# A change to a kernel

A Trainium2 kernel in raw Bass. Each change is traced through the code before it is run; then its result is given, and at the end why.

## The inputs

The reference program's inputs, by name, type and shape:

~~~text
x: float32 [12500, 32]
src: int32 [200000]
dst: int32 [200000]
edge_attr_16: float32 [200000, 16]
edge_attr_32: float32 [200000, 32]
L0_gnn_w: float32 [4, 32, 32]
L0_gnn_fc_w: float32 [1, 64]
L0_gnn_fc_b: float32 [1]
L0_gnn_bias: float32 [32]
L1_gnn_W1: float32 [32, 16]
L1_gnn_b1: float32 [16]
L1_gnn_W2: float32 [16, 32]
L1_gnn_b2: float32 [32]
L1_gnn_W3: float32 [32, 16]
L1_gnn_b3: float32 [16]
L1_gnn_W4: float32 [16, 32]
L1_gnn_b4: float32 [32]
L2_gnn_W1: float32 [80, 56]
L2_gnn_b1: float32 [56]
L2_gnn_W2: float32 [56, 32]
L2_gnn_b2: float32 [32]
L3_gnn_g: float32 [1, 32]
~~~

## The kernel

This version passes the check below. Parts that the changes do not touch are left out, as marked.

~~~python
import concourse.bass as bass
from concourse import mybir
from contextlib import ExitStack
f32 = mybir.dt.float32
bf16 = mybir.dt.bfloat16
i32 = mybir.dt.int32
ALU = mybir.AluOpType
ACT = mybir.ActivationFunctionType
AX = mybir.AxisListType
P = 128
N, E, F, HEADS, HID = 12500, 200000, 32, 4, 16
ATTR, MID = 16, 56
NJ = 100
NP_REAL = N // NJ
T = 1600
EP_REAL = E // T
# ... lines 17 to 22 stand in the diff
MAGIC = 12582912.0
W_DS = 2 + ATTR + F
# ... lines 25 to 34 stand in the diff
    def sb(self, ctx, name, shape, dt=f32):
        self.n += 1
        return ctx.enter_context(self.nc.sbuf_tensor(f"{name}_{self.n}", shape, dt))
    def ps(self, ctx, name, shape, dt=f32):
        self.n += 1
        return ctx.enter_context(self.nc.psum_tensor(f"{name}_{self.n}", shape, dt))
    def sem(self, ctx, name):
# ... lines 42 to 48 left out
    def release(self, key):
        self.nc.clear_and_free_semaphores(self.owned.pop(key))
        self.nc.all_engine_barrier()
    def dram(self, name, shape, dt=f32):
        return self.nc.dram_tensor(name, shape, dt, kind="Internal").ap()
    def setup(self, ctx):
        nc, a = self.nc, self.a
        sb = lambda name, shape, dt=f32: self.sb(ctx, name, shape, dt)
        self.irow = sb("irow", [P, P])
        self.ipart = sb("ipart", [P, 1])
        self.inode = sb("inode", [P, NJ])
        self.irow_b = sb("irow_b", [P, P], bf16)
# ... lines 61 to 66 left out
        self.zero = sb("zero", [P, T // 2])
        self.edge = sb("edge", [P, T + 2 * CH, 2])
        self.z_x = self.dram("z_x", (E_PAD + N_PAD, W_XA))
        self.z_e = self.dram("z_e", (E_PAD + N_PAD, 2 * HEADS))
        self.z_2 = self.dram("z_2", (E_PAD + N_PAD, F))
        self.s_v = self.dram("s_v", (E_PAD + 1, W_V))
        self.s_m = self.dram("s_m", (E_PAD + 1, HEADS))
        self.s_1 = self.dram("s_1", (E_PAD + 1, HID))
# ... lines 75 to 81 stand in the diff
            @block.gpsimd
            def _(pool):
                nc.gpsimd.iota(self.irow[:], [[1, P]], base=0, channel_multiplier=0,
# ... lines 85 to 91 left out
            def _(v):
# ... lines 93 to 99 left out
                nc.vector.tensor_scalar(self.ident[:], self.irow[:], self.ipart[:, 0:1], None, ALU.is_equal)
                nc.vector.tensor_scalar(self.tri[:], self.irow[:], self.ipart[:, 0:1], None, ALU.is_gt)
                nc.vector.tensor_scalar(self.ident_b[:], self.irow[:], self.ipart[:, 0:1], None, ALU.is_equal)
# ... lines 103 to 128 stand in the diff
        with ExitStack() as c:
            H = self.sb(c, "H", [P, CH, NJ])
# ... lines 131 to 142 stand in the diff
            @block.vector
            def _(v):
                key = self.edge[:, :, which]
# ... lines 146 to 149 left out
                nc.vector.tensor_scalar(kp[:], kp[:], MAGIC, MAGIC, ALU.add, ALU.subtract)
                v.drain().then_inc(s_dig, 1)
                nc.vector.scalar_tensor_tensor(kj[:], kp[:], -float(NJ), key, ALU.mult, ALU.add)
# ... lines 153 to 164 stand in the diff
                            v.drain().then_inc(s_add, 1)
                    v.drain()
                v.wait_ge(s_mm, NIT * NS + 2)
                nc.vector.tensor_tensor(H[:], H[:], Hp[:, 1, :, 0:NJ], ALU.add)
# ... lines 169 to 175 left out
                v.drain().then_inc(s_rs, 1)
                v.wait_ge(s_pre, 1)
# ... lines 178 to 197 left out
            def _(pool):
                pool.wait_ge(s_dig, 1)
                with pool.Fori(0, NIT) as i:
                    hold(pool, s_mm, i * NS + 2, tick)
                    nc.gpsimd.tensor_copy(kbp[:], kp[:, bass.ds(i * 2 * TB, 2 * TB)]).then_inc(s_kp, 1)
# ... lines 203 to 211 stand in the diff
                pe.sem_inc(s_mm, 1)
                pe.sem_inc(s_add, 1)
                with pe.Fori(0, NIT) as i:
# ... lines 215 to 220 stand in the diff
                            mm = nc.tensor.matmul(Hp[:, s // GS, k, 0:NJ], ohp[:, s % 2, k, :], ohj[:, s % 2, k, 0:NJ],
                                                  start=(s % GS == 0 and k % 4 == 0), stop=(s % GS == GS - 1),
                                                  skip_group_check=True)
# ... lines 224 to 230 stand in the diff
            pay = self.sb(c, "pay", [P, 2, TB, W])
            pos = self.sb(c, "pos", [P, 2, TB], i32)
            kb = self.sb(c, "kb", [P, 2, 2 * TB + 2 * CH])
            ohp = self.sb(c, "ohp", [P, 4, CH, P], bf16)
            ohj = self.sb(c, "ohj", [P, 4, CH, P], bf16)
# ... lines 236 to 242 stand in the diff
            pD = self.ps(c, "pD", [P, CH, P])
            pG = self.ps(c, "pG", [P, CH, P])
            names = ("s_oh", "s_T", "s_cp", "s_S", "s_L", "s_G", "s_C", "s_D", "s_pos", "tick", "s_pre")
            s_oh, s_T, s_cp, s_S, s_L, s_G, s_C, s_D, s_pos, tick, s_prep = (self.sem(c, n) for n in names)
            s_ld = [self.sem(c, "s_ld") for _ in range(2)]
# ... lines 248 to 255 stand in the diff
            @block.vector
            def _(v):
                def onehots(s, buf):
                    for k in range(CH):
                        t = s * CH + k
# ... lines 261 to 266 stand in the diff
                v.drain().then_inc(s_prep, 1)
# ... lines 268 to 296 stand in the diff
                    nc.scalar.copy(ohTb[:, buf], pT[:])
                    nc.scalar.copy(ohT[:, buf], pT[:]).then_inc(s_cp, 1)
                for n in range(2):
                    act.wait_ge(s_T, n + 1)
# ... lines 301 to 306 stand in the diff
            def _(pe):
                def turn(buf):
# ... lines 309 to 340 left out
            def _(pool):
                with pool.Fori(0, NIT) as i:
                    for s in range(NS):
# ... lines 344 to 347 left out
                        for k in range(CH):
                            t = (s % STEPS) * CH + k
                            nc.gpsimd.indirect_dma_start(target[:, :], bass.IndirectOffsetOnAxis(pos[:, h, t:t + 1], 0),
                                                         pay[:, h, t, :], None).then_inc(s_sc[h], 16)
                for h in range(2):
                    pool.wait_ge(s_sc[h], NIT * TB * 16)
            @block.sync
# ... lines 355 to 365 stand in the diff
        a16 = a["edge_attr_16"].rearrange("(p t) f -> p t f", t=T)
        a32 = a["edge_attr_32"].rearrange("(p t) f -> p t f", t=T)
        dsv = self.ds.rearrange("(p t) w -> p t w", t=T)
        with ExitStack() as c:
            digits = [self.sb(c, n, [P, T + 2 * CH]) for n in ("kp", "kj")]
            C = self.sb(c, "C", [P, CH, NJ])
# ... lines 372 to 378 stand in the diff
                    for lo, hi in SPLITS:
# ... lines 380 to 391 stand in the diff
        with ExitStack() as c:
            prev, last, n = (self.sb(c, k, [P, 1]) for k in ("prev", "lastk", "n"))
            lt = self.sb(c, "lt", [P, T])
            pn = self.ps(c, "pn", [P, 1])
            s_a, s_b, s_n, s_m = (self.sem(c, k) for k in ("s_a", "s_b", "s_n", "s_m"))
            block = c.enter_context(nc.Block())
            @block.vector
            def _(v):
                key = self.edge[:, 0:T, 0]
# ... lines 401 to 404 left out
                v.wait_ge(s_b, 16)
# ... lines 406 to 409 left out
                v.wait_ge(s_m, 1)
                nc.vector.tensor_copy(falls[:], pn[:])
            @block.tensor
            def _(pe):
                pe.wait_ge(s_n, 1)
                nc.tensor.matmul(pn[:], self.ones[:], n[:], start=True, stop=True).then_inc(s_m, 1)
            @block.sync
            def _(sp):
# ... lines 418 to 425 stand in the diff
                    act.dma_start(pads[:, k * piece:(k + 1) * piece], self.zero[:, 0:piece]).then_inc(self.s_lay, 16)
                act.wait_ge(self.s_lay, 48)
                with nc.allow_non_contiguous_dma(reason="key columns"):
                    act.dma_start(dsv[:, :, 0:2], self.edge[:, 0:T, :]).then_inc(self.s_lay, 16)
                for lo, hi in SPLITS:
                    act.dma_start(dsv[lo:hi, :, 2:2 + ATTR], a16[lo:hi]).then_inc(self.s_lay, 16)
                    act.dma_start(dsv[lo:hi, :, 2 + ATTR:W_DS], a32[lo:hi]).then_inc(self.s_lay, 16)
# ... lines 433 to 436 left out
            def _(sp):
                sp.wait_ge(self.s_lay, 16 * 8)
    def order_tiles(self, ctx):
        return {
            "cont": self.sb(ctx, "cont", [P, T]),
# ... lines 442 to 446 left out
    def order(self, ctx, key, o=None):
        nc = self.nc
        o = o or self.order_tiles(ctx)
        with ExitStack() as c:
# ... lines 451 to 456 left out
            s_a, s_b, s_w, s_m = (self.sem(c, n_) for n_ in ("s_a", "s_b", "s_w", "s_m"))
            block = c.enter_context(nc.Block())
            @block.sync
            def _(sp):
                sp.wait_ge(s_a, 1)
                sp.dma_start(prev[1:P, :], last[0:P - 1, :]).then_inc(s_b, 16)
                sp.wait_ge(s_b, 16)
            @block.tensor
            def _(pe):
                pe.wait_ge(s_w, 1)
                nc.tensor.matmul(pw[:], wb[:], self.ident[:], start=True, stop=True).then_inc(s_m, 1)
# ... lines 468 to 474 left out
                nc.vector.tensor_tensor(o["cont"][:, 1:T], eq[:, 1:T], eq[:, 0:T - 1], ALU.is_equal)
                v.wait_ge(s_b, 16)
                nc.vector.tensor_tensor(o["cont"][:, 0:1], eq[:, 0:1], prev[:], ALU.is_equal)
# ... lines 478 to 490 left out
                nc.vector.tensor_tensor(whole[:], whole[:], o["cont"][:, 0:1], ALU.mult)
# ... lines 492 to 509 left out
            carry = self.sb(c, "carry", [P, W])
            row = self.sb(c, "row", [P, W])
# ... lines 512 to 516 left out
            def _(pe):
                for k, (lo, hi) in enumerate(groups):
                    if k:
                        pe.wait_ge(s_d, k)
                    nc.tensor.transpose(pt[0:hi - lo, :], tail[:, lo:hi], self.ident[:]).then_inc(s_t, 1)
                    pe.wait_ge(s_s, k + 1)
                    nc.tensor.transpose(pb[:, 0:hi - lo], sT[0:hi - lo, 0:P], self.ident[0:hi - lo, 0:hi - lo]).then_inc(s_b, 1)
# ... lines 524 to 541 left out
            def _(pool):
                nc.gpsimd.indirect_dma_start(row[:], None, s[:, :], bass.IndirectOffsetOnAxis(o["fix"][:, 0:1], 0)).then_inc(s_g, 16)
                pool.wait_ge(s_r, 1)
                nc.gpsimd.indirect_dma_start(s[:, :], bass.IndirectOffsetOnAxis(o["fix"][:, 0:1], 0), row[:], None).then_inc(s_o, 16)
                pool.wait_ge(s_o, 16)
# ... lines 547 to 552 left out
            def _(pool):
                for j in range(NJ):
                    nc.gpsimd.indirect_dma_start(out[:, j, :], None, s[:, :], bass.IndirectOffsetOnAxis(idx[:, j:j + 1], 0)).then_inc(s_g, 16)
                pool.wait_ge(s_g, 16 * NJ)
    def spread(self, z, idx, rows, table=None):
# ... lines 558 to 570 left out
            def _(sp):
                if table is not None:
                    sp.dma_start(table.rearrange("(p j) f -> p j f", j=NJ), rows[:]).then_inc(s_t, 16)
                    sp.wait_ge(s_t, 16)
# ... lines 575 to 580 left out
            def _(pool):
                nc.gpsimd.indirect_dma_start(out[:], None, table[:, :], bass.IndirectOffsetOnAxis(idx, 0)).then_inc(s_g, 16)
                pool.wait_ge(s_g, 16)
# ... lines 584 to 606 left out
            def _(act):
                for g in range(G):
                    act.wait_ge(s_t, g + 1)
                    if g >= 2:
                        act.wait_ge(s_m, g - 1)
                    nc.scalar.copy(xT[0:J * K, g % 2, :], pt[g % 2][0:J * K, :]).then_inc(s_c, 1)
            @block.vector
            def _(v):
                for g in range(G):
                    v.wait_ge(s_m, g + 1)
                    post(v, g, po[g % 2])
                    v.drain().then_inc(s_p, 1)
# ... lines 619 to 622 left out
            s_z, s_l = self.sem(c, "s_z"), self.sem(c, "s_l")
            block = c.enter_context(nc.Block())
            @block.vector
            def _(v):
                nc.vector.memset(wd[:], 0.0)
                v.drain().then_inc(s_z, 1)
            @block.sync
            def _(sp):
                sp.wait_ge(s_z, 1)
                for j in range(J):
                    sp.dma_start(wd[j * K:(j + 1) * K, j * M:(j + 1) * M], w).then_inc(s_l, 16)
                sp.wait_ge(s_l, 16 * J)
        return wd[0:J * K, :]
    def row_of(self, ctx, b, n, J=1):
        nc = self.nc
        t = self.sb(ctx, "bias", [P, J, n])
        with ExitStack() as c:
            s_l = self.sem(c, "s_l")
            block = c.enter_context(nc.Block())
            @block.sync
            def _(sp):
                for j in range(J):
                    sp.dma_start(t[:, j, :], b.rearrange("(o n) -> o n", o=1).to_broadcast([P, n])).then_inc(s_l, 16)
                sp.wait_ge(s_l, 16 * J)
        return t
    def norm(self, y):
        nc = self.nc
        with ExitStack() as c:
            m, q = self.sb(c, "m", [P, NJ]), self.sb(c, "q", [P, NJ])
            sq = self.sb(c, "sq", [P, NJ, F])
            s_v, s_q = self.sem(c, "s_v"), self.sem(c, "s_q")
# ... lines 654 to 656 left out
            def _(v):
# ... lines 658 to 668 left out
                v.drain().then_inc(s_v, 1)
# ... lines 670 to 674 left out
            def _(act):
                act.wait_ge(s_v, 1)
                nc.scalar.activation(q[:], q[:], ACT.Sqrt).then_inc(s_q, 1)
    def dst_order(self, ctx):
# ... lines 679 to 695 stand in the diff
    def attention(self, d, first_d):
        nc, a = self.nc, self.a
        with ExitStack() as top:
# ... lines 699 to 701 left out
            digits = [self.sb(sorting, n, [P, T + 2 * CH]) for n in ("kp", "kj")]
            C = self.sb(sorting, "C", [P, CH, NJ])
            self.csr(sorting, digits, 1, C, first_s, last_s)
            self.ss = self.dram("ss", (E_PAD, W_SS))
            xa_d = self.dram("xa_d", (N_PAD, W_XA))
            with ExitStack() as c:
# ... lines 708 to 714 left out
                with ExitStack() as cc:
                    s_l, s_u, s_d = (self.sem(cc, n) for n in ("s_l", "s_u", "s_d"))
                    block = cc.enter_context(nc.Block())
                    @block.sync
                    def _(sp):
                        sp.dma_start(w_s[:], a["L0_gnn_w"].rearrange("h f o -> f h o")).then_inc(s_l, 16)
                        sp.dma_start(fc[:], a["L0_gnn_fc_w"].to_broadcast([F, 2 * F])).then_inc(s_l, 16)
                        sp.dma_start(fcb[:], a["L0_gnn_fc_b"].rearrange("(o n) -> o n", o=1).to_broadcast([P, 1])).then_inc(s_l, 16)
                        sp.wait_ge(s_u, 1)
                        for j in range(4):
                            sp.dma_start(ud[j * F:(j + 1) * F, j * 8:(j + 1) * 8], u[:]).then_inc(s_d, 16)
                        sp.wait_ge(s_d, 64)
                    @block.vector
                    def _(v):
                        nc.vector.memset(ud[:], 0.0)
                        v.wait_ge(s_l, 48)
# ... lines 731 to 736 left out
                def post(v, g, po):
                    o = po[:].rearrange("p (j m) -> p j m", j=4)
                    nc.vector.tensor_scalar(ab[:, 4 * g:4 * g + 4, 0:HEADS], o[:, :, 0:HEADS], fcb[:, 0:1], None, ALU.add)
                    nc.vector.tensor_copy(xa[:, 4 * g:4 * g + 4, 0:HEADS], o[:, :, HEADS:2 * HEADS])
                self.dense(self.x, 4, F, 2 * HEADS, ud[:], post)
# ... lines 742 to 771 stand in the diff
            key0 = self.sb(o_ctx, "key0", [P, 1], i32)
            s = self.order_tiles(o_ctx)
            with ExitStack() as c:
                ka = self.sb(c, "ka", [P, T, 1 + HEADS])
                s_l = self.sem(c, "s_l")
                with ExitStack() as cc:
                    block = cc.enter_context(nc.Block())
                    @block.sync
                    def _(sp):
                        sp.dma_start(ka[:], ssv[:, :, 0:1 + HEADS]).then_inc(s_l, 16)
                        sp.wait_ge(s_l, 16)
                    @block.vector
                    def _(v):
                        v.wait_ge(s_l, 16)
                        nc.vector.tensor_copy(key0[:], ka[:, 0:1, 0])
                self.order(None, ka[:, :, 0], s)
                with ExitStack() as cc:
                    s_v, s_o = self.sem(cc, "s_v"), self.sem(cc, "s_o")
                    block = cc.enter_context(nc.Block())
                    @block.vector
                    def _(v):
                        for k in range(HEADS):
                            nc.vector.tensor_tensor_scan(ka[:, :, 1 + k], s["contm"][:], ka[:, :, 1 + k], -BIG, ALU.min, ALU.max)
                        v.drain().then_inc(s_v, 1)
                    @block.sync
                    def _(sp):
                        sp.wait_ge(s_v, 1)
                        sp.dma_start(self.s_m[0:E_PAD].rearrange("(p t) w -> p t w", t=T), ka[:, :, 1:1 + HEADS]).then_inc(s_o, 16)
                        sp.wait_ge(s_o, 16)
# ... lines 801 to 808 left out
                    def _(v):
                        nc.vector.tensor_tensor(mx[:], mx[:], ab[:, :, 0:HEADS], ALU.add)
                        v.drain()
                        nc.vector.scalar_tensor_tensor(ab[:, :, HEADS:], mx[:], 0.2, mx[:], ALU.mult, ALU.max)
                self.spread(self.z_e, first_s, ab, e_d)
            tail = self.sb(o_ctx, "tail", [P, W_V])
            self.attention_edges(s, tail, key0, e_d, ssv)
            self.join(s, tail, W_V, self.s_v, False)
            with ExitStack() as c:
                r = self.sb(c, "r", [P, NJ, W_V])
                self.fetch(self.s_v, last_s, r)
                self.attention_nodes(r)
    def attention_edges(self, s, tail, key0, e_d, ssv):
# ... lines 822 to 896 stand in the diff
        with ExitStack() as c:
            w = self.sb(c, "w0", [HF, F])
            y = self.sb(c, "y", [P, NJ, F])
            bias = self.row_of(c, a["L0_gnn_bias"], F)
            d0 = self.sb(c, "d0", [P, NJ, HEADS])
            with ExitStack() as cc:
                s_l = self.sem(cc, "s_l")
                block = cc.enter_context(nc.Block())
                @block.sync
                def _(sp):
                    sp.dma_start(w[:], a["L0_gnn_w"].rearrange("h f o -> (h f) o")).then_inc(s_l, 16)
                @block.vector
                def _(v):
# ... lines 910 to 919 left out
                    for k in range(HEADS):
                        at = r[:, :, k * F:(k + 1) * F]
# ... lines 922 to 929 left out
    def gather_sum(self, d, y_d, s_dram, tail):
        nc = self.nc
        sv = s_dram[0:E_PAD].rearrange("(p t) w -> p t w", t=T)
        with ExitStack() as c:
            buf = self.sb(c, "buf", [P, 2, TB, HID])
            idx = self.sb(c, "idx", [P, 2, TB], i32)
            cb = self.sb(c, "cb", [P, 2, TB])
            s_g = [self.sem(c, "s_g") for _ in range(2)]
            s_st = [self.sem(c, "s_st") for _ in range(2)]
# ... lines 939 to 942 left out
            def _(act):
                with act.Fori(0, NIT) as i:
                    for h in range(2):
                        hold(act, s_free[h], i + 1, tick)
                        nc.scalar.copy(idx[:, h, :], self.src_i[:, bass.ds((i * 2 + h) * TB, TB)]).then_inc(s_i, 1)
# ... lines 948 to 960 left out
                        nc.vector.tensor_copy(cb[:, h, :], d["cont"][:, bass.ds((i * 2 + h) * TB, TB)])
# ... lines 962 to 983 left out
            tail = self.sb(c, "tail", [P, HID])
# ... lines 985 to 1003 left out
                    def _(v):
                        nc.vector.tensor_tensor(h[:], h[:], y[:], ALU.add)
                        v.drain()
                        nc.vector.tensor_tensor(h[:], h[:], b_in[:].to_broadcast([P, NJ, HID]), ALU.add)
                        v.drain()
                        nc.vector.tensor_scalar(h[:], h[:], 0.0, None, ALU.max)
# ... lines 1010 to 1029 left out
            tail = self.sb(top, "tail", [P, F])
# ... lines 1031 to 1039 left out
                V = self.sb(c, "V", [P, 2, TB, F])
                idx = self.sb(c, "idx", [P, 2, TB], i32)
                cb = self.sb(c, "cb", [P, 2, 2, TB])
# ... lines 1043 to 1050 left out
                    s_m, s_l = self.sem(cc, "s_m"), self.sem(cc, "s_l")
                    block = cc.enter_context(nc.Block())
                    @block.vector
                    def _(v):
                        nc.vector.memset(w1[:], 0.0)
                        nc.vector.memset(b1[:], 1.0)
                        nc.vector.memset(tail[:], -BIG)
                        v.drain().then_inc(s_m, 1)
# ... lines 1059 to 1068 left out
                s_ld = [self.sem(c, "s_ld") for _ in range(2)]
                s_st = [self.sem(c, "s_st") for _ in range(2)]
# ... lines 1071 to 1076 left out
                    def load(i, h):
                        at = bass.ds((i * 2 + h) * TB, TB)
                        sp.dma_start(et[:, h, :, F:2 * F], z[:, at, :]).then_inc(s_ld[h], 16)
                        sp.dma_start(et[:, h, :, 2 * F:D], dsv[:, at, 2:2 + ATTR]).then_inc(s_ld[h], 16)
                    def store(i, h):
                        sp.dma_start(sv[:, bass.ds((i * 2 + h) * TB, TB), :], V[:, h]).then_inc(s_st[h], 16)
# ... lines 1083 to 1108 left out
                        nc.vector.tensor_copy(cb[:, h, 0, :], d["cont"][:, bass.ds((i * 2 + h) * TB, TB)])
# ... lines 1110 to 1186 left out
                    def _(v):
                        nc.vector.tensor_tensor(y[:], y[:], self.x[:], ALU.max)
                        v.drain()
                        nc.vector.tensor_tensor(y[:], y[:], self.x[:], ALU.add)
# ... lines 1191 to 1198 left out
                def _(v):
                    nc.vector.tensor_tensor(y[:], self.x[:], self.edge_sum[:], ALU.add)
# ... lines 1201 to 1204 left out
            def _(sp):
                for lo, hi in SPLITS:
                    sp.dma_start(self.out.rearrange("(p j) f -> p j f", j=NJ)[lo:hi], self.x[lo:hi]).then_inc(s_o, 16)
                sp.wait_ge(s_o, 32)
# ... lines 1209 to 1237 left out
~~~

## The check

Each version is built for the chip and then run in the instruction-level simulator with its race detector on. The run must end, and the outputs must be finite and agree with the reference within bounds. A version can fail by a data race, a semaphore race, a deadlock, NaN or inf, wrong values, a read of memory that it has not written, or a refusal by the build. The simulator fills memory that was never written with NaN and refuses most reads of bytes that still belong to an earlier tile.

## Change 1, to the kernel above

~~~diff
--- before.py
+++ after.py
@@ -17,6 +17,7 @@
 N_PAD, E_PAD = P * NJ, P * T
 TB = 32
 NIT = T // (2 * TB)
+LAST = NIT - 1
 CH = 8
 STEPS = TB // CH
 BIG = 3.4e38
@@ -25,10 +26,51 @@
 W_XA = HEADS + F
 W_SS = 1 + W_XA + F
 W_V = HEADS * F + HEADS + F
+BY_POOL, BY_ACT = 2, 3
+POOL_HEADS = 2
+TBA = 50
 SPLITS = ((0, 112), (112, 125))
 def hold(eng, sem, value, tick):
     eng.wait_ge(sem, value)
-    eng.sem_inc(tick, 1)
+    if not isinstance(value, int):
+        eng.sem_inc(tick, 1)
+class SpreadFill:
+    def __init__(self, b, c, d, z, table):
+        self.b, self.d, self.z = b, d, z
+        self.zt = b.sb(c, "zt", [P, 2, TB, W_XA])
+        self.carry = b.sb(c, "carry", [P, W_XA])
+        self.cb = b.sb(c, "cb", [P, TB])
+        b.first_rows(table, b.key0_i[:, 0:1], self.carry)
+        self.s_z = [b.sem(c, "s_zl") for _ in range(2)]
+        self.s_f, self.s_d, self.tick = (b.sem(c, n) for n in ("s_f", "s_d", "tick"))
+    def load(self, sp, i, h):
+        sp.dma_start(self.zt[:, h], self.z[:, bass.ds((i * 2 + h) * TB, TB), :]).then_inc(self.s_z[h], 16)
+    def free(self, sp, i, h):
+        hold(sp, self.s_d, i * 2 + h + 1, self.tick)
+    def columns(self, v, i, h, lo, hi):
+        nc = self.b.nc
+        if lo == 0:
+            hold(v, self.s_z[h], (i + 1) * 16, self.tick)
+            v.drain()
+            nc.vector.tensor_copy(self.cb[:], self.d["cont"][:, bass.ds((i * 2 + h) * TB, TB)])
+            v.drain()
+        for f in range(lo, hi):
+            nc.vector.tensor_tensor_scan(self.zt[:, h, :, f], self.cb[:], self.zt[:, h, :, f], self.carry[:, f:f + 1], ALU.mult, ALU.add)
+        if hi == W_XA:
+            v.drain()
+            nc.vector.tensor_copy(self.carry[:], self.zt[:, h, TB - 1, :]).then_inc(self.s_f, 1)
+    def first(self, v):
+        self.columns(v, 0, 0, 0, W_XA)
+    def scan(self, v, i, s):
+        n = W_XA // STEPS
+        h, k = s // STEPS, s % STEPS
+        if h == 0:
+            self.columns(v, i, 1, k * n, (k + 1) * n)
+        else:
+            self.columns(v, i + 1, 0, k * n, (k + 1) * n)
+    def deliver(self, act, i, h, pay):
+        hold(act, self.s_f, i * 2 + h + 1, self.tick)
+        self.b.nc.scalar.copy(pay[:, h, :, 1:1 + W_XA], self.zt[:, h]).then_inc(self.s_d, 1)
 class Build:
     def __init__(self, nc, a, out):
         self.nc, self.a, self.out, self.n, self.owned = nc, a, out, 0, {}
@@ -75,7 +117,7 @@
         self.s_1b = self.dram("s_1b", (E_PAD + 1, HID))
         self.s_2 = self.dram("s_2", (E_PAD + 1, F))
         with ExitStack() as c:
-            ki = self.sb(c, "ki", [P, T, 2], i32)
+            ki = self.sb(c, "ki", [P, 2, T], i32)
             s_in, s_io, s_ms = (self.sem(c, n) for n in ("s_in", "s_io", "s_ms"))
             self.s_z = self.sem(ctx, "s_z")
             block = c.enter_context(nc.Block())
@@ -103,26 +145,15 @@
                 nc.vector.tensor_scalar(self.tri_b[:], self.irow[:], self.ipart[:, 0:1], None, ALU.is_gt)
                 nc.vector.tensor_copy(self.irow_b[:], self.irow[:])
                 v.wait_ge(s_in, 16 * 6)
-                nc.vector.tensor_copy(self.edge[:, 0:T, :], ki[:])
+                nc.vector.tensor_copy(self.edge[:, 0:T, 0], ki[:, 0, :])
+                nc.vector.tensor_copy(self.edge[:, 0:T, 1], ki[:, 1, :])
             @block.sync
             def _(sp):
                 sp.wait_ge(s_ms, 1)
                 for lo, hi in SPLITS:
                     sp.dma_start(self.x[lo:hi], a["x"].rearrange("(p j) f -> p j f", j=NJ)[lo:hi]).then_inc(s_in, 16)
-                    with nc.allow_non_contiguous_dma(reason="keys interleaved"):
-                        for k, name in ((0, "dst"), (1, "src")):
-                            sp.dma_start(ki[lo:hi, :, k], a[name].rearrange("(p t) -> p t", t=T)[lo:hi]).then_inc(s_in, 16)
-                n = 0
-                for z in (self.z_x, self.z_e, self.z_2):
-                    w = z.shape[1]
-                    rows = z[0:E_PAD].rearrange("(p t) w -> p (t w)", p=P)
-                    for k in range(2 * w):
-                        sp.dma_start(rows[:, k * T // 2:(k + 1) * T // 2], self.zero[:]).then_inc(self.s_z, 16)
-                        n += 1
-                for s in (self.s_v, self.s_m, self.s_1, self.s_1b, self.s_2):
-                    sp.dma_start(s[E_PAD:E_PAD + 1, :], self.zero[0:1, 0:s.shape[1]]).then_inc(self.s_z, 16)
-                    n += 1
-                self.zeroed = 16 * n
+                    for k, name in ((0, "dst"), (1, "src")):
+                        sp.dma_start(ki[lo:hi, k, :], a[name].rearrange("(p t) -> p t", t=T)[lo:hi]).then_inc(s_in, 16)
     def csr(self, ctx, digits, which, C, first, last):
         nc = self.nc
         kp, kj = digits
@@ -131,12 +162,15 @@
             cnt, incl, start, full, t1, t2 = (self.sb(c, n, [P, NJ]) for n in ("cnt", "incl", "start", "full", "t1", "t2"))
             kbp = self.sb(c, "kbp", [P, 2 * TB])
             kbj = self.sb(c, "kbj", [P, 2 * TB])
+            kbv = self.sb(c, "kbv", [P, 2 * TB])
+            nkb = self.sb(c, "nkb", [P, 2 * TB])
+            sq = self.sb(c, "sq", [P, BY_ACT, P])
             ohp = self.sb(c, "ohp", [P, 2, CH, P], bf16)
             ohj = self.sb(c, "ohj", [P, 2, CH, P], bf16)
             Hp = self.ps(c, "Hp", [P, 2, CH, P])
             pre = self.ps(c, "pre", [P, 1])
-            names = ("s_dig", "s_kp", "s_oj", "s_op", "s_mm", "s_add", "s_rs", "s_pre", "tick")
-            s_dig, s_kp, s_oj, s_op, s_mm, s_add, s_rs, s_pre, tick = (self.sem(c, n) for n in names)
+            names = ("s_dig", "s_kp", "s_oa", "s_oj", "s_op", "s_mm", "s_add", "s_rs", "s_pre", "tick")
+            s_dig, s_kp, s_oa, s_oj, s_op, s_mm, s_add, s_rs, s_pre, tick = (self.sem(c, n) for n in names)
             block = c.enter_context(nc.Block())
             NS = 2 * STEPS
             GS = NS // 2
@@ -153,12 +187,15 @@
                 v.drain()
                 with v.Fori(0, NIT) as i:
                     nc.vector.tensor_copy(kbj[:], kj[:, bass.ds(i * 2 * TB, 2 * TB)])
+                    nc.vector.tensor_copy(kbv[:], kp[:, bass.ds(i * 2 * TB, 2 * TB)])
                     v.drain()
                     for s in range(NS):
                         hold(v, s_mm, i * NS + s + 1, tick)
                         for k in range(CH):
                             oh = nc.vector.tensor_scalar(ohj[:, s % 2, k, 0:NJ], self.irow_b[:, 0:NJ],
                                                          kbj[:, s * CH + k:s * CH + k + 1], None, ALU.is_equal)
+                        for k in range(BY_POOL + BY_ACT, CH):
+                            oh = nc.vector.tensor_scalar(ohp[:, s % 2, k, :], self.irow_b[:], kbv[:, s * CH + k:s * CH + k + 1], None, ALU.is_equal)
                         oh.then_inc(s_oj, 1)
                         if s % GS == 1:
                             nc.vector.tensor_tensor(H[:], H[:], Hp[:, (s // GS + 1) % 2, :, 0:NJ], ALU.add)
@@ -203,9 +240,23 @@
                     hold(pool, s_kp, i + 1, tick)
                     for s in range(NS):
                         hold(pool, s_mm, i * NS + s + 1, tick)
-                        for k in range(CH):
+                        for k in range(BY_POOL):
                             oh = nc.gpsimd.tensor_scalar(ohp[:, s % 2, k, :], self.irow_b[:], kbp[:, s * CH + k:s * CH + k + 1], None, ALU.is_equal)
                         oh.then_inc(s_op, 1)
+            @block.scalar
+            def _(act):
+                act.wait_ge(s_dig, 1)
+                with act.Fori(0, NIT) as i:
+                    nc.scalar.activation(nkb[:], kp[:, bass.ds(i * 2 * TB, 2 * TB)], ACT.Copy, scale=-1.0)
+                    for s in range(NS):
+                        act.drain()
+                        for k in range(BY_ACT):
+                            t = s * CH + BY_POOL + k
+                            nc.scalar.activation(sq[:, k, :], self.irow[:], ACT.Square, bias=nkb[:, t:t + 1])
+                        act.drain()
+                        hold(act, s_mm, i * NS + s + 1, tick)
+                        nc.scalar.activation(ohp[:, s % 2, BY_POOL:BY_POOL + BY_ACT, :], sq[:], ACT.Relu, bias=1.0, scale=-1.0).then_inc(s_oa, 1)
+                    act.drain()
             @block.tensor
             def _(pe):
                 pe.sem_inc(s_mm, 1)
@@ -215,6 +266,7 @@
                     for s in range(NS):
                         hold(pe, s_oj, i * NS + s + 1, tick)
                         hold(pe, s_op, i * NS + s + 1, tick)
+                        hold(pe, s_oa, i * NS + s + 1, tick)
                         if s % GS == 0:
                             hold(pe, s_add, i * 2 + s // GS + 1, tick)
                         for k in range(CH):
@@ -224,7 +276,7 @@
                         mm.then_inc(s_mm, 1)
                 pe.wait_ge(s_rs, 1)
                 nc.tensor.matmul(pre[:], self.tri[:], incl[:, NJ - 1:NJ], start=True, stop=True).then_inc(s_pre, 1)
-    def sort(self, digits, C, W, rows, prepare, loads, fill):
+    def sort(self, digits, C, W, rows, prepare, loads):
         nc = self.nc
         kp, kj = digits
         with ExitStack() as c:
@@ -236,7 +288,7 @@
             ohT = self.sb(c, "ohT", [P, 2, CH, P])
             ohTb = self.sb(c, "ohTb", [P, 2, CH, P], bf16)
             Lm = self.sb(c, "Lm", [P, CH, P], bf16)
-            g = self.sb(c, "g", [P, CH, NJ])
+            g = self.sb(c, "g", [P, 2, CH, NJ])
             posf = self.sb(c, "posf", [P, CH])
             pT = self.ps(c, "pT", [P, CH, P], bf16)
             pS = self.ps(c, "pS", [P, CH, P])
@@ -248,8 +300,9 @@
             s_sc = [self.sem(c, "s_sc") for _ in range(2)]
             s_free = [self.sem(c, "s_free") for _ in range(2)]
             s_pay = self.sem(c, "s_pay")
-            extra = prepare(c)
-            nload = loads(None, None, None, None, extra)
+            fill = prepare(c)
+            nload = loads(None, None, None, None)
+            nkey = 1 if fill else 2
             block = c.enter_context(nc.Block())
             NS = 2 * STEPS
             target = rows
@@ -261,6 +314,12 @@
                         nc.vector.tensor_scalar(ohp[:, buf, k, :], self.irow_b[:], kb[:, 0, t:t + 1], None, ALU.is_equal)
                         nc.vector.tensor_scalar(ohj[:, buf, k, 0:NJ], self.irow_b[:, 0:NJ], kb[:, 1, t:t + 1], None, ALU.is_equal)
                     v.drain().then_inc(s_oh, 1)
+                def place(s):
+                    h, o = s // STEPS, (s % STEPS) * CH
+                    v.drain()
+                    nc.vector.tensor_reduce(posf[:], g[:, s % 2], AX.X, ALU.add)
+                    v.drain()
+                    nc.vector.tensor_copy(pos[:, h, o:o + CH], posf[:]).then_inc(s_pos, 1)
                 nc.vector.memset(pay[:], 0.0)
                 nc.vector.tensor_copy(kb[:, 0, 0:2 * CH], kp[:, 0:2 * CH])
                 nc.vector.tensor_copy(kb[:, 1, 0:2 * CH], kj[:, 0:2 * CH])
@@ -268,29 +327,30 @@
                 onehots(0, 0)
                 onehots(1, 1)
                 v.drain()
-                with v.Fori(0, NIT) as i:
+                if fill:
+                    fill.first(v)
+                def round_(i):
                     nc.vector.tensor_copy(kb[:, 0, :], kp[:, bass.ds(i * 2 * TB, 2 * TB + 2 * CH)])
                     nc.vector.tensor_copy(kb[:, 1, :], kj[:, bass.ds(i * 2 * TB, 2 * TB + 2 * CH)])
                     for s in range(NS):
                         h = s // STEPS
-                        if s % STEPS == 0:
-                            hold(v, s_ld[h], (i + 1) * (16 * nload), tick)
-                            v.drain()
-                            fill(v, i, h, pay, extra)
-                            v.drain().then_inc(s_pay, 1)
                         hold(v, s_S, i * NS + s + 1, tick)
                         nc.vector.tensor_tensor(Lm[:], pS[:], self.tri_b[:].unsqueeze(1).to_broadcast([P, CH, P]), ALU.mult).then_inc(s_L, 1)
+                        if s > 0:
+                            place(s - 1)
                         onehots(s + 2, (s + 2) % 4)
+                        if fill and not (isinstance(i, int) and s >= STEPS):
+                            fill.scan(v, i, s)
                         hold(v, s_G, i * NS + s + 1, tick)
                         hold(v, s_D, i * NS + s + 1, tick)
                         nc.vector.tensor_tensor(C[:], C[:], pD[:, :, 0:NJ], ALU.add).then_inc(s_C, 1)
-                        nc.vector.tensor_tensor(g[:], pG[:, :, 0:NJ], ohj[:, s % 4, :, 0:NJ], ALU.mult)
-                        v.drain()
-                        nc.vector.tensor_reduce(posf[:], g[:], AX.X, ALU.add)
-                        v.drain()
-                        o = (s % STEPS) * CH
-                        nc.vector.tensor_copy(pos[:, h, o:o + CH], posf[:]).then_inc(s_pos, 1)
-                    v.drain()
+                        nc.vector.tensor_tensor(g[:, s % 2], pG[:, :, 0:NJ], ohj[:, s % 4, :, 0:NJ], ALU.mult)
+                    v.drain()
+                    place(NS - 1)
+                    v.drain()
+                with v.Fori(0, LAST) as i:
+                    round_(i)
+                round_(LAST)
             @block.scalar
             def _(act):
                 def copies(buf):
@@ -301,6 +361,13 @@
                     copies(n)
                 with act.Fori(0, NIT) as i:
                     for s in range(NS):
+                        h = s // STEPS
+                        if s % STEPS == 0:
+                            hold(act, s_ld[h], (i + 1) * (16 * nload), tick)
+                            at = bass.ds((i * 2 + h) * TB, TB)
+                            if fill:
+                                fill.deliver(act, i, h, pay)
+                            nc.scalar.copy(pay[:, h, :, 0:nkey], self.edge[:, at, 2 - nkey:2]).then_inc(s_pay, 1)
                         hold(act, s_T, i * NS + s + 3, tick)
                         copies(s % 2)
             @block.tensor
@@ -355,11 +422,16 @@
             def _(sp):
                 sp.wait_ge(s_prep, 1)
                 for h in range(2):
-                    loads(sp, 0, h, (pay, s_ld[h]), extra)
+                    loads(sp, 0, h, (pay, s_ld[h]))
+                    if fill:
+                        fill.load(sp, 0, h)
                 with sp.Fori(0, NIT - 1) as i:
                     for h in range(2):
+                        if fill:
+                            fill.free(sp, i, h)
+                            fill.load(sp, i + 1, h)
                         hold(sp, s_sc[h], (i + 1) * (TB * 16), tick)
-                        loads(sp, i + 1, h, (pay, s_ld[h]), extra)
+                        loads(sp, i + 1, h, (pay, s_ld[h]))
     def sort_by_dst(self, first_d, last_d):
         nc, a = self.nc, self.a
         self.ds = self.dram("ds", (E_PAD, W_DS))
@@ -372,7 +444,7 @@
             falls = self.sb(c, "falls", [P, 1], i32)
             self.lay_down(falls, dsv, a16, a32)
             self.csr(c, digits, 0, C, first_d, last_d)
-            def loads(sp, i, h, to, extra):
+            def loads(sp, i, h, to):
                 if sp is not None:
                     pay, done = to
                     at = bass.ds((i * 2 + h) * TB, TB)
@@ -380,12 +452,21 @@
                         sp.dma_start(pay[lo:hi, h, :, 2:2 + ATTR], a16[lo:hi, at, :]).then_inc(done, 16)
                         sp.dma_start(pay[lo:hi, h, :, 2 + ATTR:W_DS], a32[lo:hi, at, :]).then_inc(done, 16)
                 return 4
-            def fill(v, i, h, pay, extra):
-                nc.vector.tensor_copy(pay[:, h, :, 0:2], self.edge[:, bass.ds((i * 2 + h) * TB, TB), :])
             self.laid_down()
             unsorted = nc.values_load(falls[0:1, 0:1], min_val=0, max_val=E_PAD)
             with nc.If(unsorted > 0):
-                self.sort(digits, C, W_DS, self.ds, lambda c: None, loads, fill)
+                self.sort(digits, C, W_DS, self.ds, lambda c: None, loads)
+                self.reload_keys()
+    def reload_keys(self):
+        nc = self.nc
+        with ExitStack() as c:
+            s_l = self.sem(c, "s_l")
+            block = c.enter_context(nc.Block())
+            @block.sync
+            def _(sp):
+                with nc.allow_non_contiguous_dma(reason="key columns of the sorted rows"):
+                    sp.dma_start(self.edge[:, 0:T, :], self.ds.rearrange("(p t) w -> p t w", t=T)[:, :, 0:2]).then_inc(s_l, 16)
+                sp.wait_ge(s_l, 16)
     def lay_down(self, falls, dsv, a16, a32):
         nc = self.nc
         self.s_lay = self.sem(self.top, "s_lay")
@@ -418,8 +499,20 @@
                 sp.wait_ge(s_a, 1)
                 sp.dma_start(prev[1:P, :], last[0:P - 1, :]).then_inc(s_b, 16)
                 sp.wait_ge(s_b, 16)
+                n = 0
+                for z in (self.z_x, self.z_e, self.z_2):
+                    w = z.shape[1]
+                    rows = z[0:E_PAD].rearrange("(p t) w -> p (t w)", p=P)
+                    for k in range(2 * w):
+                        sp.dma_start(rows[:, k * T // 2:(k + 1) * T // 2], self.zero[:]).then_inc(self.s_z, 16)
+                        n += 1
+                for s in (self.s_v, self.s_m, self.s_1, self.s_1b, self.s_2):
+                    sp.dma_start(s[E_PAD:E_PAD + 1, :], self.zero[0:1, 0:s.shape[1]]).then_inc(self.s_z, 16)
+                    n += 1
+                self.zeroed = 16 * n
             @block.scalar
             def _(act):
+                act.wait_ge(s_b, 16)
                 pads = self.ds[E:E_PAD].rearrange("a w -> (a w)").rearrange("(p c) -> p c", p=P)
                 piece = pads.shape[1] // 3
                 for k in range(3):
@@ -679,17 +772,9 @@
         nc = self.nc
         self.src_i = self.sb(ctx, "src_i", [P, T], i32)
         self.key0_i = self.sb(ctx, "key0_i", [P, 1], i32)
-        with ExitStack() as c:
-            s_l = self.sem(c, "s_l")
-            block = c.enter_context(nc.Block())
-            @block.sync
-            def _(sp):
-                with nc.allow_non_contiguous_dma(reason="key columns of the sorted rows"):
-                    sp.dma_start(self.edge[:, 0:T, :], self.ds.rearrange("(p t) w -> p t w", t=T)[:, :, 0:2]).then_inc(s_l, 16)
-                sp.wait_ge(s_l, 16)
+        with nc.Block() as block:
             @block.vector
             def _(v):
-                v.wait_ge(s_l, 16)
                 nc.vector.tensor_copy(self.src_i[:], self.edge[:, 0:T, 1])
                 nc.vector.tensor_copy(self.key0_i[:], self.edge[:, 0:1, 0])
         return self.order(ctx, self.edge[:, 0:T, 0])
@@ -742,30 +827,13 @@
                 self.spread(self.z_x, first_d, xa, xa_d)
             z = self.z_x[0:E_PAD].rearrange("(p t) w -> p t w", t=T)
             dsv = self.ds.rearrange("(p t) w -> p t w", t=T)
-            def prepare(c):
-                zt = self.sb(c, "zt", [P, 2, TB, W_XA])
-                carry = self.sb(c, "carry", [P, W_XA])
-                cb = self.sb(c, "cb", [P, TB])
-                self.first_rows(xa_d, self.key0_i[:, 0:1], carry)
-                return zt, carry, cb
-            def loads(sp, i, h, to, extra):
+            def loads(sp, i, h, to):
                 if sp is not None:
                     pay, done = to
                     at = bass.ds((i * 2 + h) * TB, TB)
-                    sp.dma_start(extra[0][:, h], z[:, at, :]).then_inc(done, 16)
                     sp.dma_start(pay[:, h, :, 1 + W_XA:W_SS], dsv[:, at, 2 + ATTR:W_DS]).then_inc(done, 16)
-                return 2
-            def fill(v, i, h, pay, extra):
-                zt, carry, cb = extra
-                at = bass.ds((i * 2 + h) * TB, TB)
-                nc.vector.tensor_copy(cb[:], d["cont"][:, at])
-                nc.vector.tensor_copy(pay[:, h, :, 0], self.edge[:, at, 1])
-                v.drain()
-                for f in range(W_XA):
-                    nc.vector.tensor_tensor_scan(pay[:, h, :, 1 + f], cb[:], zt[:, h, :, f], carry[:, f:f + 1], ALU.mult, ALU.add)
-                v.drain()
-                nc.vector.tensor_copy(carry[:], pay[:, h, TB - 1, 1:1 + W_XA])
-            self.sort(digits, C, W_SS, self.ss, prepare, loads, fill)
+                return 1
+            self.sort(digits, C, W_SS, self.ss, lambda c: SpreadFill(self, c, d, z, xa_d), loads)
             sorting.close()
             o_ctx = top.enter_context(ExitStack())
             ssv = self.ss.rearrange("(p t) w -> p t w", t=T)
@@ -822,75 +890,111 @@
         nc = self.nc
         ze = self.z_e[0:E_PAD].rearrange("(p t) w -> p t w", t=T)
         sv = self.s_v[0:E_PAD].rearrange("(p t) w -> p t w", t=T)
-        with ExitStack() as c:
-            row = self.sb(c, "row", [P, 2, TB, W_SS])
-            ex = self.sb(c, "ex", [P, 2, TB, 2 * HEADS])
+        ROUNDS = T // (2 * TBA)
+        HF = HEADS * F
+        with ExitStack() as c:
+            row = self.sb(c, "row", [P, 2, TBA, W_SS])
+            ex = self.sb(c, "ex", [P, 2, TBA, 2 * HEADS])
             ecar = self.sb(c, "ecar", [P, 2 * HEADS])
-            V = self.sb(c, "V", [P, 2, TB, W_V])
-            e = self.sb(c, "e", [P, 2, TB, HEADS])
-            p = self.sb(c, "p", [P, 2, TB, HEADS])
-            cb = self.sb(c, "cb", [P, 2, TB])
+            V = self.sb(c, "V", [P, 2, TBA, W_V])
+            e = self.sb(c, "e", [P, 2, TBA, HEADS])
+            p = self.sb(c, "p", [P, 2, TBA, HEADS])
+            cb = self.sb(c, "cb", [P, 2, TBA])
             self.first_rows(e_d, key0[:, 0:1], ecar)
             s_ld = [self.sem(c, "s_ld") for _ in range(2)]
             s_st = [self.sem(c, "s_st") for _ in range(2)]
-            s_e, s_p, s_r, s_v, tick = (self.sem(c, n) for n in ("s_e", "s_p", "s_r", "s_v", "tick"))
-            block = c.enter_context(nc.Block())
+            s_vf = [self.sem(c, "s_vf") for _ in range(2)]
+            names = ("s_e", "s_p", "s_x", "s_m", "s_v", "tick")
+            s_e, s_p, s_x, s_m, s_v, tick = (self.sem(c, n) for n in names)
+            block = c.enter_context(nc.Block())
+            def spot(i, h):
+                return bass.ds((i * 2 + h) * TBA, TBA)
             @block.vector
             def _(v):
+                def scores(i, h):
+                    nc.vector.tensor_copy(cb[:, h, :], s["cont"][:, spot(i, h)])
+                    hold(v, s_ld[h], (i + 1) * 32, tick)
+                    v.drain()
+                    for k in range(2 * HEADS):
+                        nc.vector.tensor_tensor_scan(ex[:, h, :, k], cb[:, h, :], ex[:, h, :, k], ecar[:, k:k + 1], ALU.mult, ALU.add)
+                    v.drain()
+                    nc.vector.tensor_copy(ecar[:], ex[:, h, TBA - 1, :])
+                    nc.vector.tensor_tensor(e[:, h], ex[:, h, :, 0:HEADS], row[:, h, :, 1:1 + HEADS], ALU.add)
+                    v.drain()
+                    nc.vector.scalar_tensor_tensor(e[:, h], e[:, h], 0.2, e[:, h], ALU.mult, ALU.max)
+                    v.drain()
+                    nc.vector.tensor_tensor(e[:, h], e[:, h], ex[:, h, :, HEADS:], ALU.subtract).then_inc(s_e, 1)
+                def sums(i, h):
+                    b = i * 2 + h
+                    for k in range(POOL_HEADS, HEADS):
+                        if k == POOL_HEADS:
+                            hold(v, s_p, b + 1, tick)
+                            hold(v, s_vf[h], i + 1, tick)
+                        nc.vector.tensor_tensor(V[:, h, :, k * F:(k + 1) * F], row[:, h, :, 1 + HEADS:1 + W_XA],
+                                                p[:, h, :, k:k + 1].to_broadcast([P, TBA, F]), ALU.mult)
+                    if POOL_HEADS < HEADS:
+                        v.drain().then_inc(s_x, 1)
+                    hold(v, s_x, (1 + (POOL_HEADS < HEADS)) * (b + 1), tick)
+                    hold(v, s_m, b + 1, tick)
+                    for k in range(W_V):
+                        nc.vector.tensor_tensor_scan(V[:, h, :, k], cb[:, h, :], V[:, h, :, k], tail[:, k:k + 1], ALU.mult, ALU.add)
+                    v.drain()
+                    nc.vector.tensor_copy(tail[:], V[:, h, TBA - 1, :]).then_inc(s_v, 1)
                 nc.vector.memset(tail[:], 0.0)
-                with v.Fori(0, NIT) as i:
-                    for h in range(2):
-                        nc.vector.tensor_copy(cb[:, h, :], s["cont"][:, bass.ds((i * 2 + h) * TB, TB)])
-                        hold(v, s_ld[h], (i + 1) * 32, tick)
-                        v.drain()
-                        for k in range(2 * HEADS):
-                            nc.vector.tensor_tensor_scan(ex[:, h, :, k], cb[:, h, :], ex[:, h, :, k], ecar[:, k:k + 1], ALU.mult, ALU.add)
-                        v.drain()
-                        nc.vector.tensor_copy(ecar[:], ex[:, h, TB - 1, :])
-                        nc.vector.tensor_tensor(e[:, h], ex[:, h, :, 0:HEADS], row[:, h, :, 1:1 + HEADS], ALU.add)
-                        v.drain()
-                        nc.vector.scalar_tensor_tensor(p[:, h], e[:, h], 0.2, e[:, h], ALU.mult, ALU.max)
-                        v.drain()
-                        nc.vector.tensor_tensor(e[:, h], p[:, h], ex[:, h, :, HEADS:], ALU.subtract)
-                        v.drain().then_inc(s_e, 1)
-                        hold(v, s_p, i * 2 + h + 1, tick)
-                        for k in range(HEADS):
-                            nc.vector.tensor_tensor(V[:, h, :, k * F:(k + 1) * F], row[:, h, :, 1 + HEADS:1 + W_XA],
-                                                    p[:, h, :, k:k + 1].to_broadcast([P, TB, F]), ALU.mult)
-                        nc.vector.tensor_copy(V[:, h, :, HEADS * F:HEADS * F + HEADS], p[:, h])
-                        nc.vector.tensor_copy(V[:, h, :, HEADS * F + HEADS:], row[:, h, :, 1 + W_XA:])
-                        v.drain().then_inc(s_r, 1)
-                        for k in range(W_V):
-                            nc.vector.tensor_tensor_scan(V[:, h, :, k], cb[:, h, :], V[:, h, :, k], tail[:, k:k + 1], ALU.mult, ALU.add)
-                        v.drain().then_inc(s_v, 1)
-                        nc.vector.tensor_copy(tail[:], V[:, h, TB - 1, :])
+                scores(0, 0)
+                with v.Fori(0, ROUNDS - 1) as i:
+                    scores(i, 1)
+                    sums(i, 0)
+                    scores(i + 1, 0)
+                    sums(i, 1)
+                    v.drain()
+                scores(ROUNDS - 1, 1)
+                sums(ROUNDS - 1, 0)
+                sums(ROUNDS - 1, 1)
             @block.scalar
             def _(act):
-                with act.Fori(0, NIT) as i:
+                with act.Fori(0, ROUNDS) as i:
                     for h in range(2):
                         hold(act, s_e, i * 2 + h + 1, tick)
                         nc.scalar.activation(p[:, h], e[:, h], ACT.Exp).then_inc(s_p, 1)
+                        hold(act, s_vf[h], i + 1, tick)
+                        nc.scalar.copy(V[:, h, :, HF + HEADS:], row[:, h, :, 1 + W_XA:])
+                        hold(act, s_p, i * 2 + h + 1, tick)
+                        nc.scalar.copy(V[:, h, :, HF:HF + HEADS], p[:, h]).then_inc(s_x, 1)
+            @block.gpsimd
+            def _(pool):
+                with pool.Fori(0, ROUNDS) as i:
+                    for h in range(2):
+                        hold(pool, s_p, i * 2 + h + 1, tick)
+                        hold(pool, s_vf[h], i + 1, tick)
+                        for k in range(POOL_HEADS):
+                            m = nc.gpsimd.tensor_tensor(V[:, h, :, k * F:(k + 1) * F], row[:, h, :, 1 + HEADS:1 + W_XA],
+                                                        p[:, h, :, k:k + 1].to_broadcast([P, TBA, F]), ALU.mult)
+                        m.then_inc(s_m, 1)
             @block.sync
             def _(sp):
                 def load(i, h):
-                    at = bass.ds((i * 2 + h) * TB, TB)
-                    sp.dma_start(row[:, h], ssv[:, at, :]).then_inc(s_ld[h], 16)
-                    sp.dma_start(ex[:, h], ze[:, at, :]).then_inc(s_ld[h], 16)
+                    sp.dma_start(row[:, h], ssv[:, spot(i, h), :]).then_inc(s_ld[h], 16)
+                    sp.dma_start(ex[:, h], ze[:, spot(i, h), :]).then_inc(s_ld[h], 16)
+                def taken(i, h):
+                    hold(sp, s_x, (1 + (POOL_HEADS < HEADS)) * (i * 2 + h + 1), tick)
+                    hold(sp, s_m, i * 2 + h + 1, tick)
                 def store(i, h):
-                    sp.dma_start(sv[:, bass.ds((i * 2 + h) * TB, TB), :], V[:, h]).then_inc(s_st[h], 16)
+                    hold(sp, s_v, i * 2 + h + 1, tick)
+                    sp.dma_start(sv[:, spot(i, h), :], V[:, h]).then_inc(s_st[h], 16)
                 for h in range(2):
+                    sp.sem_inc(s_vf[h], 1)
                     load(0, h)
-                with sp.Fori(0, NIT - 1) as i:
+                with sp.Fori(0, ROUNDS - 1) as i:
                     for h in range(2):
-                        hold(sp, s_v, i * 2 + h + 1, tick)
+                        taken(i, h)
+                        load(i + 1, h)
                         store(i, h)
-                        hold(sp, s_st[h], i * 16 + 16, tick)
-                        load(i + 1, h)
+                        hold(sp, s_st[h], i * 16 + 16, s_vf[h])
                 for h in range(2):
-                    sp.wait_ge(s_v, 2 * (NIT - 1) + h + 1)
-                    store(NIT - 1, h)
+                    store(ROUNDS - 1, h)
                 for h in range(2):
-                    sp.wait_ge(s_st[h], 16 * NIT)
+                    sp.wait_ge(s_st[h], 16 * ROUNDS)
     def attention_nodes(self, r):
         nc, a = self.nc, self.a
         HF = HEADS * F
~~~

### Trace

1. Hunks in order.
 - Constants `LAST`, `BY_POOL`, `BY_ACT`, `POOL_HEADS`, `TBA`. `hold` ticks only for a non-int value. New class `SpreadFill` has `zt`, `carry`, `cb`, `s_z[2]`, `s_f`, `s_d`, `tick`.
 - setup: `ki` becomes [P,2,T] with two casts into `edge`; the zero-fill DMAs leave.
 - csr: `kbv`, `nkb`, `sq`, `s_oa`. `ohp` is split: Pool k 0-1, ACT k 2-4, DVE k 5-7.
 - sort: `g` is doubled and `place(s-1)` is delayed. The vector wait on `s_ld` is removed. ACT fills `pay`, and the last round is peeled.
 - sort_by_dst: `reload_keys` inside the If. lay_down: takes the zero fill, and ACT waits `s_b`.
 - dst_order: no load. attention: new loads and fill.
 - attention_edges: 50-row tiles, ACT and Pool work, `s_x`, `s_m`, `s_vf`.

2. Setup counts. Each of two splits issues 1 + 2 DMAs, six in all, matching `v.wait_ge(s_in, 16 * 6)`. Elements of `ki[:, 0, :]` and `ki[:, 1, :]` go to edge columns 0 and 1. The `ki` pad writer is in left-out lines. Zero-fill count: 2*(36+8+32)+5 = 157 DMAs, set in `self.zeroed` in lay_down, which is traced before spread. `self.zero` was written in an earlier block.

3. csr on ACT. `nkb` = -key, then `act.drain()`, three Square ops with bias `nkb[:, t:t+1]`, a drain, then Relu(1 - sq). For integer keys this gives exactly 1 at a match and 0 elsewhere. The next step drains before `sq` is rewritten, and the round ends with a drain before `nkb` is. Slot `ohp[s % 2]` is guarded by `hold(act, s_mm, i * NS + s + 1, tick)`, and PE adds `s_oa`. Column split: 0-1, 2-4, 5-7 covers all eight. The DVE's `kbv` copy is drained before use. The Trainium skill allows immediate bias and scale. This place closes.

4. SpreadFill. W_XA = 36, STEPS = 4, n = 9; at k = 3 `hi` = 36, so `s_f` rises once per half. `first` gives `s_f` = 1 for (0,0). Round 0 steps 0-3 give 2, steps 4-7 give 3. ACT asks 1 at (0,0), 2 at (0,1), 3 at (1,0). Could ACT at step 4 block the vector before its step 3 scan? ACT has by then copied turn index 5, and vector step 3 needs only index 3, so no cycle. `carry` and `cb` are rewritten only after drains. `zt` reload follows `s_d` in `free`. The peeled round scans only (LAST,1), as (LAST,0) was done in round LAST-1. Closes.

5. `pay`. ACT waits `s_ld[h]`, and SP issues those loads only after `s_sc[h]`. The last ACT copy raises `s_pay`; the Trainium skill calls the ACT queue strict FIFO. The initial memset precedes `s_prep`, hence the loads. Closes for `pay`.

6. The removed vector wait guarded more than `pay`. Question: what now orders `nc.vector.tensor_copy(pos[:, h, o:o + CH], posf[:])` of round i after the scatters of round i-1 that read `pos[:, h, t:t + 1]`? Before, `hold(v, s_ld[h], (i + 1) * (16 * nload), tick)` did: `s_ld[0]` of round 1 follows SP's `hold(sp, s_sc[0], TB * 16)`, so the 32 scatters of round 0 half 0 were complete.

7. First sort (`fill` is None), round 1. Vector step 0 waits `s_S` >= 9, `s_G` and `s_D`. Step 1 waits `s_S` >= 10 and runs `place(0)`, writing `pos[:, 0, 0:8]`. Can an indirect wait reach `s_sc[0]`? ACT waits `s_ld[0]` at (1,0) and then copies turn index s+2 = 2 of round 1. The transposed one-hots for steps 0 and 1 of round 1 were copied by ACT at steps 6 and 7 of round 0, before that wait.

8. Could PE wait for copy 2 before S(1)? PE lines are left out. The pT reuse that needs copy 2 is the turn of index 3, whose one-hots the vector makes in step 1 after `place(0)`. S(1) itself needs copy 1 only. No printed chain carries `s_sc[0]` >= 512 to `place(0)`. Pool signals nothing to the vector in the printed vector loop. So the index write and the round 0 scatters of t = 0..7 are unordered. That sort is under the If, so it needs unsorted input.

9. Second sort (with fill). At round i step 0 the vector waits `s_z[1]` >= 16(i+1). SP issued that load after `hold(sp, s_sc[0], i*512)`, so half 0 is ordered. At step 4 `s_z[0]` >= 16(i+2) follows `s_sc[1]` >= 512i, so half 1 is ordered. In round LAST `not (isinstance(i, int) and s >= STEPS)` drops that scan. `place(4)` at step 5 then writes `pos[:, 1, 0:8]`, while ACT's `s_ld[1]` wait at step 4 gates only copy 6. The same hole is there, without the If.

10. `g`, `pG`: g(s) is read by `place(s)` one step later, with slots alternating and a drain first. Any PE wait on `s_pos` is in left-out lines. The `posf` reuse is drained.

11. `reload_keys` runs after sort's final `s_sc` waits. Unsorted or not, `edge` equals the `ds` keys. Descriptors per engine: 8*1600 = 12800, under 65535. Closes.

12. attention_edges. `e` is rewritten for (i+1,0) after sums(i,0) waited `s_p`. `V` reuse is gated by `s_vf`, raised after `s_st`. `s_x` is raised by ACT and by the vector, once each per half. The vector issues scores(0,1) before sums(0,0), so ACT can finish halves 0 and 1, giving `s_x` = 2 with no vector increment. SP's `taken(0,0)` asks `s_x` >= 2 and `s_m` >= 1; both can hold while DVE still reads `row[:, 0]` for heads 2-3. `load(1, 0)` then overwrites it. The vector's own wait is sound, as its increment comes first. This is a second fault: a wait met by the wrong increments.

13. Weighing. The `pos` overwrite comes in the sorts, ahead of attention_edges: round 1 of the first sort if input is unsorted, else the last round of the second. The `s_x` ambiguity lies behind it. The forecast is a data race first, with the semaphore race as the next likely report.

Verdict before the run: it fails with a data race (chance of passing: 8 in 100).

### Result

The version failed with a data race.

~~~text
RaceCondition: Single-core race (core 0)
READ(kb_167) without proper synchronization with prior op WRITE(kb_167) which is DVE instruction #4832, but this READ is only synchronized with DVE instructions through #4830.
Prior Instruction I-3910 : DVE TensorCopy out=[dt.float32@kb_167_set:[[160, 128], [1, 80]]] in=[dt.float32@kp_115_set:R[DVE_tmp_3917][[1616, 128], [1, 80]]] 
Current Instruction I-3929 : DVE TensorScalarPtr out=[dt.bfloat16@ohp_168_set+2048:[[4096, 128], [1, 128]]] in=[dt.bfloat16@irow_b_4_set:[[128, 128], [1, 128]], dt.float32@kb_167_set+16:[[160, 128], [1, 1]]] op0=AluOpType.is_equal reverse0=False op1=AluOpType.bypass reverse1=False apply_transpose=False is_tensor_scalar_addr=False is_scalar_tensor_tensor=False is_tensor_tensor_scan=False negate_second_output=False 
~~~

## Trying a fix

The READ is I-3929, reading `kb_167` at offset 16 into `ohp` offset 2048: `onehots(2, 2)`, k = 0, in step 0. The WRITE, DVE #4832, is I-3910, the round's copy of 80 columns into `kb[:, 0, :]`; the read is ordered only through #4830. Step 0 skips `place`, whose drain serves later steps. Change 1 removed the `hold(v, s_ld[h], ...)` and `v.drain()` that stood between. A repair must supply the drain, or a semaphore wait that covers the copies. The same removal dropped the order of `pos` after the scatters (trace steps 6 to 9), so both lines return. Trace step 12's fault is mended too: ACT runs a half ahead, so two of its increments satisfy `s_x` >= 2. The vector needs its own semaphore `s_h`.

~~~diff
--- before.py
+++ after.py
@@ -335,4 +335,7 @@
                     for s in range(NS):
                         h = s // STEPS
+                        if s % STEPS == 0:
+                            hold(v, s_ld[h], (i + 1) * (16 * nload), tick)
+                            v.drain()
                         hold(v, s_S, i * NS + s + 1, tick)
                         nc.vector.tensor_tensor(Lm[:], pS[:], self.tri_b[:].unsqueeze(1).to_broadcast([P, CH, P]), ALU.mult).then_inc(s_L, 1)
@@ -905,6 +908,6 @@
             s_st = [self.sem(c, "s_st") for _ in range(2)]
             s_vf = [self.sem(c, "s_vf") for _ in range(2)]
-            names = ("s_e", "s_p", "s_x", "s_m", "s_v", "tick")
-            s_e, s_p, s_x, s_m, s_v, tick = (self.sem(c, n) for n in names)
+            names = ("s_e", "s_p", "s_x", "s_h", "s_m", "s_v", "tick")
+            s_e, s_p, s_x, s_h, s_m, s_v, tick = (self.sem(c, n) for n in names)
             block = c.enter_context(nc.Block())
             def spot(i, h):
@@ -934,6 +937,6 @@
                                                 p[:, h, :, k:k + 1].to_broadcast([P, TBA, F]), ALU.mult)
                     if POOL_HEADS < HEADS:
-                        v.drain().then_inc(s_x, 1)
-                    hold(v, s_x, (1 + (POOL_HEADS < HEADS)) * (b + 1), tick)
+                        v.drain().then_inc(s_h, 1)
+                    hold(v, s_x, b + 1, tick)
                     hold(v, s_m, b + 1, tick)
                     for k in range(W_V):
@@ -978,5 +981,7 @@
                     sp.dma_start(ex[:, h], ze[:, spot(i, h), :]).then_inc(s_ld[h], 16)
                 def taken(i, h):
-                    hold(sp, s_x, (1 + (POOL_HEADS < HEADS)) * (i * 2 + h + 1), tick)
+                    hold(sp, s_x, i * 2 + h + 1, tick)
+                    if POOL_HEADS < HEADS:
+                        hold(sp, s_h, i * 2 + h + 1, tick)
                     hold(sp, s_m, i * 2 + h + 1, tick)
                 def store(i, h):
~~~

The drain orders both `kb` copies before step 0's one-hots, and the restored wait follows SP's wait for the scatters, so `pos` is free again. The loads it awaits depend only on earlier vector rounds, so it adds no cycle. With `s_x` raised by ACT alone and `s_h` by the vector, each wait counts one engine. One more semaphore is used. The risk is in left-out lines: PE may wait for `s_pos`, which `place` now raises a step later. Chance of passing: 77 in 100.

The patched version passed the check.

The pass confirms that the drain closes the `kb` race; the patched version was not run on a chip. No run tested the `pos` wait or the `s_h` split alone, so neither is proven. The wait gives up part of the change: the vector again waits for loads only ACT and Pool now need. A wait on `s_sc[h]` in `place` would be narrower, but it was not run, and the order of `kb` at s = 0 would still have to be supplied. The drain at s = 4 duplicates that of `place`.

## Why change 1 failed

Program order on the DVE does not order a read after the write it depends on: the message asks for synchronization even between two DVE operations, which a drain or a semaphore wait can give. The `v.drain()` in the old `if s % STEPS == 0:` block supplied it before the change. At s > 0 the drain inside `place` does so.

The Trainium skill's VectorE page also calls a same-engine read-after-write unsafe, but it measured that one intervening DVE op removes the staleness. Here `Lm` stands between both `kb` copies and the reads, so harm on a chip is unlikely.

The trace in hindsight. The forecast of a data race was right, but by a wrong cause: steps 6 to 9 blamed `pos`, while the reported buffer is `kb`. Step 1 recorded only "The vector wait on `s_ld` is removed"; the two drains of the same block went too, and no step followed the `kb` copy to `onehots(2, 2)`.

Step 13 rightly puts the `pos` overwrite ahead of attention_edges, but is false in taking it for the first race: the `kb` read is met already at s = 0 of round 0, and the earliest `pos` clash named was at step 1 of round 1.

Steps 7 to 9 rested partly on left-out PE and Pool lines. The failing run stopped before either the `pos` or the `s_x` doubt could show, and the patched version mends both together with `kb`, so no run shows either fault by itself. For `s_x`, the printed lines bear step 12 out as to SP's wait. Its "The vector's own wait is sound" stands: the vector's own increment comes first.

To carry over. When a block with a wait is removed from an engine's loop, list its drains as well, and for each one find the earlier writes and the later reads on that engine that no other drain or semaphore wait orders, especially in a step where a helper that drains is skipped, as `place` is at s = 0.
